# A change to a kernel

A Trainium2 kernel in raw Bass. Each change is traced through the code before it is run; then its result is given, and at the end why.

## The inputs

From the reference program:

~~~python
kernel_name = 'mk_gps_d1_gnn_r8_030bc3'
~~~

The reference program's inputs, by name, type and shape:

~~~text
x: float32 [3750, 256]
src: int32 [60000]
dst: int32 [60000]
edge_type_8: int32 [60000]
L0_gnn_conv_weights: float32 [8, 4, 256, 64]
L0_gnn_attn_l: float32 [8, 4, 64]
L0_gnn_attn_r: float32 [8, 4, 64]
L0_gnn_h_bias: float32 [256]
L0_mix_w_qkv: float32 [256, 768]
L0_mix_b_qkv: float32 [768]
L0_mix_kln_g: float32 [32]
L0_mix_kln_b: float32 [32]
L0_mix_vln_g: float32 [32]
L0_mix_vln_b: float32 [32]
L0_mix_w1: float32 [256, 256]
L0_mix_b1: float32 [256]
L0_mix_w2: float32 [256, 256]
L0_mix_b2: float32 [256]
L0_ffn_attention_mask: float32 [8, 1, 1, 512]
L0_ffn_wr: float32 [256, 1]
L0_ffn_br: float32 [1]
L0_ffn_w1: float32 [256, 1024]
L0_ffn_b1: float32 [1024]
L0_ffn_w2: float32 [1024, 256]
L0_ffn_b2: float32 [256]
~~~

## The kernel

This version passes the check below. Parts that the changes do not touch are left out, as marked.

~~~python
from contextlib import ExitStack
import concourse.bass as bass
from concourse import mybir
F32 = mybir.dt.float32
BF16 = mybir.dt.bfloat16
I32 = mybir.dt.int32
ALU = mybir.AluOpType
ACT = mybir.ActivationFunctionType
AX = mybir.AxisListType
SUM = bass.bass_isa.ReduceOp.add
N, D = 3750, 256
P = 125
W = N // P
K = D // 128
R, H, HD = 8, 4, 64
HC = HD + 1
ROW = H * HC
E = 60000
J = 8
CH = P * J
NC = E // CH
PIECES = 3
U = 4
# ... lines 24 to 27 left out
BLK = 3
# ... lines 29 to 33 left out
PARTS = ((0, 112), (112, P))
ROUNDS = ((25, 0), (18, 0), (12, 1), (6, 1), (0, 1))
def wait(eng, signal, value):
    if not isinstance(value, int) or value > 0:
        eng.wait_ge(signal, value)
class Steps:
    def __init__(self, eng, counter, settle=None):
        self.eng, self.counter, self.base, self.k, self.settle = eng, counter, 0, 0, settle
    def at(self, base):
        self.base, self.k = base, 0
    def __call__(self, ins):
        self.k += 1
        ins.then_inc(self.counter, 1)
        self.eng.wait_ge(self.counter, self.base + self.k)
        if self.settle and not isinstance(self.base, int):
            self.settle(self.eng)
# ... lines 50 to 52 left out
def graph_layer(nc, a, out):
    with ExitStack() as ctx:
        def sb(name, shape, dt=F32):
            return ctx.enter_context(nc.sbuf_tensor(name, shape, dt))
        def sem(name):
# ... lines 58 to 63 stand in the diff
        acc = sb("acc", [128, W, ROW])
        ring = sb("ring", [128, U, J, ROW])
# ... lines 66 to 68 left out
        wer = sb("wer", [128, K, R * H])
# ... lines 70 to 79 left out
        ident = sb("ident", [128, 128])
        headmask = sb("headmask", [128, 128])
        ones = sb("ones", [128, 128])
        iota = sb("iota", [128, P])
        nodecol = sb("nodecol", [128, W])
        wbase = sb("wbase", [128, W])
# ... lines 86 to 89 left out
        epsc = sb("epsc", [128, 1])
# ... lines 91 to 98 stand in the diff
        penA = penAZ[:, :, 0, :]
# ... lines 100 to 110 stand in the diff
        pcolf = sb("pcolf", [128, 1])
        psh = sb("psh", [128, len(ROUNDS)], I32)
# ... lines 113 to 117 left out
        banks = []
# ... lines 119 to 125 left out
        flat_acc = acc[:, :, :].rearrange("p w c -> p (w c)")
        attn_b = [flat_acc[:, i * R * D:(i + 1) * R * D].rearrange("p (q d) -> p q d", d=HD) for i in range(2)]
        attn_prod = flat_acc[:, 2 * R * D:3 * R * D].rearrange("p (q d) -> p q d", d=HD)
        sq = flat_acc[:, 6144:6144 + 2 * D]
# ... lines 130 to 139 stand in the diff
        flat_ring = ring[:, :, :, :].rearrange("p u j c -> p (u j c)")
# ... lines 141 to 146 left out
        def scratch(*shape, parts=128):
            size = 1
            for n in shape:
                size *= n
            taken[0] += size
# ... lines 152 to 161 stand in the diff
        e_cur = scratch(2, H, J)
        cmx = [scratch(4, H, J) for _ in range(2)]
# ... lines 164 to 166 left out
        diff = scratch(2, H, J)
        ex = scratch(U, H, J)
# ... lines 169 to 177 stand in the diff
        wcol, wsel = (spare[:, (H + i) * W:(H + 1 + i) * W] for i in range(2))
# ... lines 179 to 195 left out
        dhot = [arena[:, 2 * CH + i * CH // 2:2 * CH + (i + 1) * CH // 2].bitcast(BF16) for i in range(2)]
        ehot = [words((3 + i) * CH, P, J) for i in range(3)]
# ... lines 198 to 222 left out
        idx_ready = sem("idx_ready")
# ... lines 224 to 233 left out
        kv_done = sem("kv_done")
        er_done = sem("er_done")
        er_out = sem("er_out")
# ... lines 237 to 247 left out
        masks_ready = sem("masks_ready")
# ... lines 249 to 252 left out
        idx_staged = sem("idx_staged")
# ... lines 254 to 258 left out
        er_further = sem("er_further")
# ... lines 260 to 264 left out
        pens_staged = sem("pens_staged")
# ... lines 266 to 275 left out
        diff_ready = sem("diff_ready")
# ... lines 277 to 287 stand in the diff
        kept_further = sem("kept_further")
# ... lines 289 to 312 left out
        def settle(eng):
            eng.sem_inc(settled, 1)
        def chunks(eng, body, windows=False):
            known = []
            def load(c):
                return eng.value_load(hi[0:1, bass.ds(c, 1)], min_val=0, max_val=W - 1)
            def chunk(c, n, u):
                if not windows:
                    return body(c, n, u)
                later = []
                body(c, n, u, known[-5:], lambda: later.append(load(c + 3)))
                known.extend(later)
            if windows:
                known += [None, None, load(0), load(1), load(2)]
            for u in range(U):
                chunk(u, 0, u)
            kept = [eng.alloc_register(f"window{k}_{eng.engine.name}") for k in range(5)] if windows else []
            for reg, value in zip(kept, known[-5:]):
                eng.reg_mov(reg, value)
            with eng.Fori(1, NC // U - 1) as n:
                known = [eng.snap(reg, min_val=0, max_val=W - 1) for reg in kept]
                for u in range(U):
                    chunk(n * U + u, n, u)
                for reg, value in zip(kept, known[-5:]):
                    eng.reg_mov(reg, value)
            known = [eng.snap(reg, min_val=0, max_val=W - 1) for reg in kept]
            for u in range(U):
                chunk(NC - U + u, NC // U - 1, u)
            return known[-5:]
        def ffn_pairs(eng, hidden, rows):
            hidden(0, 0)
            def pair(i, last=False):
# ... lines 345 to 348 left out
                rows(2 * i + 1, 1)
            pair(0)
# ... lines 351 to 356 stand in the diff
                    body(w)
        @block.sync
        def _(sp):
# ... lines 360 to 366 left out
            for at in (0, E + 1):
                sp.dma_start(dst_pad[0:1, at:at + 1], sentinel[:, :]).then_inc(dst_copied, 16)
            for ap, to in ((a["src"], src_t), (a["edge_type_8"], typ_t)):
                sp.dma_start(to[0:P], dram(ap, 0, [[J, P], [CH, NC], [1, J]])).then_inc(idx_loaded, 16)
            sp.wait_ge(dst_copied, 48)
            sp.dma_start(dst10[0:P], dram(dst_pad, 0, [[J, P], [CH, NC], [1, J + 2]])).then_inc(edges_loaded, 16)
            for i, at in enumerate((1, CH)):
                sp.dma_start(dst_ends[i:i + 1, :], dram(dst_pad, at, [[0, 1], [CH, NC]]), allow_slow_non_contiguous=True)\
# ... lines 375 to 380 stand in the diff
                    sp.wait_ge(feat_even_out, 2 * t + 2)
                    sp.wait_ge(feat_odd_out, 2 * t + 2)
                    for p0, p1 in PARTS:
# ... lines 384 to 389 stand in the diff
            sp.wait_ge(feat_odd_done, 2 * W)
            sp.wait_ge(er_done, W)
# ... lines 392 to 402 stand in the diff
                    sp.dma_start(out[bass.ds(b * BN, BN), :].rearrange("(w p) d -> p w d", p=P)[p0:p1],
                                 acc[p0:p1, bass.ds(b * BLK, BLK), 0:D]).then_inc(out_written, 16)
            sp.wait_ge(out_written, 32 * NB)
        @block.gpsimd
        def _(pool):
            own = Steps(pool, pool_step, settle)
# ... lines 409 to 425 left out
            def window_pair(i):
                for u in range(2):
                    t = 2 * i + u
                    rows = x_sb[0:P, bass.ds(t, 1), :].rearrange("p w d -> p (w d)")
# ... lines 430 to 473 left out
        def _(act):
# ... lines 475 to 502 left out
            s.activation(wqT, banks[7].rearrange("p (k n) -> p k n", k=K), ACT.Copy).then_inc(wqT_ready, 1)
# ... lines 504 to 510 stand in the diff
            def feat_even(t, u, q):
                act.wait_ge(feat_even_done, 2 * t + q + 1)
                s.activation(stage[u][0:P, 4 * q:4 * q + 2, :], feat_ps[0][0:P], ACT.Copy).then_inc(feat_even_out, 1)
            def window_pair_act(i, last=False):
                for u in range(2):
                    t = 2 * i + u
                    wait(act, table_written[u], 32 * i)
# ... lines 518 to 529 left out
            window_pair_act(0)
# ... lines 531 to 536 stand in the diff
                    act.wait_ge(mix_h, b * K + k + 1)
                    if k == 0 and (not isinstance(b, int) or b >= 2):
# ... lines 539 to 543 left out
            with act.Fori(1, NB // 2) as i:
# ... lines 545 to 572 stand in the diff
                if not isinstance(c, int) or c >= U:
                    act.wait_ge(scaled_vector, c - U + 1)
                s.activation(ex[0:P, u], diff[0:P, u % 2], ACT.Exp).then_inc(ex_ready, 1)
                act.wait_ge(ex_ready, c + 1)
                for j in range(JV, J):
                    for h in range(H):
                        part = ring[0:P, u, j, h * HC:(h + 1) * HC]
                        s.activation(part, part, ACT.Copy, scale=ex[0:P, u, h, j:j + 1]).then_inc(scaled_scalar, 1)
            def chunk_act(c, n, u, win, load_next):
# ... lines 582 to 585 left out
                s.activation(fac[:, 2:3], fac[:, 1:2], ACT.Exp).then_inc(fac_exp, 1)
                load_next()
                if not isinstance(c, int) or c < NC - U + 1:
                    stage_chunk(c + U - 1, (u + U - 1) % U)
                if not isinstance(c, int) or c >= 2:
                    keep(c - 2, u, win[0], win[1])
            win = chunks(act, chunk_act, windows=True)
            edge_weights(NC - 1, (NC - 1) % U)
            keep(NC - 2, (NC - 2) % U, win[0], win[1])
            keep(NC - 1, (NC - 1) % U, win[1], win[2])
            act.wait_ge(x2_var, 1)
            s.activation(rstd[0:P, :], mv[0:P, :, 1], ACT.Sqrt, bias=epsc[0:P, :]).then_inc(x2_std, 1)
            def y_block(b, u):
                for i in range(BLK):
# ... lines 600 to 628 left out
        def _(pe):
            mm = nc.tensor.matmul
# ... lines 631 to 647 left out
            def window(t, u):
                pe.wait_ge(xnT_ready, t + 1)
                for q in range(R // 2):
                    done, taken = ((feat_even_done, feat_even_out), (feat_odd_done, feat_odd_out))[q % 2]
                    wait(pe, taken, 2 * t + q // 2)
                    for r in range(2):
                        for k in range(K):
# ... lines 655 to 669 stand in the diff
                for hb in range(K):
                    ins = mm(banks[7][:, hb * 128:(hb + 1) * 128], kv_s[0:P, u, hb * 128:(hb + 1) * 128],
# ... lines 672 to 691 left out
            for hb in range(K):
                mm(banks[0][:, hb * D:(hb + 1) * D], kvd[:, hb, :], wqT[:, hb, :], start=(hb == 0), stop=True,
                   skip_group_check=True)
                ins = mm(banks[1][:, hb:hb + 1], kvd[:, hb, :], bq[:, hb:hb + 1], start=(hb == 0), stop=True,
                         skip_group_check=True)
# ... lines 697 to 741 left out
            pe.sem_inc(sum_further, 1)
            def sum_er(c, n, u, lo, up):
                v = u % 2
                wait(pe, carried, 2 * (c - 1))
                pe.wait_ge(pens_staged, c + 1)
                for q in range(2):
                    ins = turn(banks[2 + v][0:4, (2 + q) * P:(3 + q) * P], pens_now[0:P, u, q, :], ident[0:P, 0:P])
# ... lines 749 to 766 stand in the diff
            def turn_tails(c, n, u):
# ... lines 768 to 771 left out
                turn(banks[2 + v][0:4, P:2 * P], runB[v][0:P, :, 0], ident[0:P, 0:P]).then_inc(tails_turned, 1)
            def turn_carry(c, n, u):
# ... lines 774 to 780 stand in the diff
            def spread_fac(c, u):
                pe.wait_ge(facdiag_ready, c + 1)
                pe.wait_ge(diff_ready, c + 1)
                mm(banks[4 + u % 2][:, 2 * H:3 * H], ones[0:4, :], facdiag[:, :], start=True, stop=True,
                   skip_group_check=True).then_inc(fac_spread, 1)
            def place_sums(c, u, lo, up, between=None):
                pe.wait_ge(ehot_first, c + 1)
                pe.wait_ge(scaled_vector, c + 1)
# ... lines 789 to 800 stand in the diff
                    for j in range(J):
                        ins = mm(banks[1][0:P, 0:ROW], ehot[2][0:P, j, :], ring[0:P, u, j, :],
                                 start=(j == 0), stop=(j == J - 1))
                    ins.then_inc(sum_further, 1)
                further(pe, lo, up, sum_of)
# ... lines 806 to 812 stand in the diff
                if not isinstance(c, int) or c >= 1:
                    spread_fac(c - 1, (u - 1) % U)
# ... lines 815 to 817 left out
            first, second = (pe.value_load(hi[0:1, k:k + 1], min_val=0, max_val=W - 1) for k in range(2))
            sum_er(0, 0, 0, first, second)
            win = chunks(pe, chunk_pe, windows=True)
# ... lines 821 to 874 left out
        def _(dve):
# ... lines 876 to 919 left out
            for k in range(K):
                cols = waug[:, k, :, :].rearrange("p r (h c) -> p (r h) c", c=HC)
                for i, to in enumerate((cols[:, :, HD], wer[:, k, :])):
# ... lines 923 to 934 stand in the diff
                if not isinstance(t, int) or t >= 2:
                    dve.wait_ge(xn_turned, t - 1)
                    dve.wait_ge(xn_added, t - 1)
# ... lines 938 to 943 stand in the diff
                    wait(dve, table_written[u], 32 * i)
                    for q in range(2):
                        dve.wait_ge(feat_odd_done, 2 * t + q + 1)
# ... lines 947 to 952 stand in the diff
                    dve.wait_ge(kstd_ready, t + 1)
                    v_.reciprocal(var16[0:P, 1, :], var16[0:P, 1, :]).then_inc(krstd_ready, 1)
                    dve.wait_ge(krstd_ready, t + 1)
                    wait(dve, kv_summed, t)
                    v_.tensor_tensor(kv_s[0:P, u, :].rearrange("p (q d) -> p q d", d=MD),
# ... lines 958 to 965 stand in the diff
                v_.memset(penB[0:P], NEG)
                own(v_.tensor_scalar(pen[0:P], pen[0:P], -1.0, -NEG, ALU.add, ALU.mult))
# ... lines 968 to 976 left out
                own(v_.tensor_copy(pen1[0:P], penZ[0:P, :, 0].unsqueeze(2).to_broadcast([P, NC, H])))
# ... lines 978 to 991 stand in the diff
            window_pair_dve(0)
# ... lines 993 to 1009 left out
            def mix_add(b, u):
                for i in range(BLK):
                    t = b * BLK + i
                    dve.wait_ge(mix_out, t + 1)
                    rows = x_sb[0:P, bass.ds(t, 1), :].rearrange("p w d -> p (w d)")
                    v_.tensor_tensor(rows, rows, banks[4 + (u * BLK + i) % 2][0:P, 0:D], ALU.add).then_inc(mix_added, 1)
            dve.wait_ge(xn_added, W)
# ... lines 1017 to 1037 stand in the diff
                return part.rearrange("p c h j -> p (c h) j") if len(part.shape) == 4 else part.rearrange("p c j -> p (c j)")
            def scores(c, n, u, up):
# ... lines 1040 to 1042 left out
                dve.wait_ge(er_further, up + 1)
# ... lines 1044 to 1059 left out
            def carry(c, n, u):
# ... lines 1061 to 1066 left out
                v_.tensor_tensor_scan(gx[:, v, 1:P + 1], penT[:, v, 0:P], tails[:, 0:P], gx[:, 1 - v, P:P + 1],
                                      ALU.add, ALU.max).then_inc(carried, 1)
                v_.tensor_tensor_scan(reverse(hx[:, v, 0:P]), reverse(penT[:, v, P:2 * P]), reverse(tails[:, P:2 * P]), NEG,
                                      ALU.add, ALU.max).then_inc(carried, 1)
                dve.wait_ge(carried, 2 * (c + 1))
                carry_own(v_.tensor_tensor(fac[:, 0:1], gx[:, v, 0:1], hx[:, v, 0:1], ALU.max))
                v_.tensor_tensor(fac[:, 1:2], gx[:, v, 0:1], fac[:, 0:1], ALU.subtract).then_inc(fac_diff, 1)
# ... lines 1074 to 1080 stand in the diff
                weight_own.at(2 * c)
                dve.wait_ge(carry_back, c + 1)
# ... lines 1083 to 1087 left out
                v_.tensor_tensor(diff[0:P, v], e_cur[0:P, v], peak[0:P], ALU.subtract).then_inc(diff_ready, 1)
            def scale(c, u):
                dve.wait_ge(ex_ready, c + 1)
                part = ring[0:P, u, 0:JV].rearrange("p j (h c) -> p j h c", c=HC)
                v_.tensor_tensor(part, part, ex[0:P, u, :, 0:JV].rearrange("p h j -> p j h").unsqueeze(3)
                                 .to_broadcast([P, JV, H, HC]), ALU.mult).then_inc(scaled_vector, 1)
            def place(c, u):
# ... lines 1095 to 1118 stand in the diff
                if not isinstance(c, int) or c >= 1:
# ... lines 1120 to 1122 left out
                if not isinstance(c, int) or c >= 1:
                    place(c - 1, before)
                    scale(c - 1, before)
# ... lines 1126 to 1144 stand in the diff
            spread_dst(0, 0, 0, first, second)
            win = chunks(dve, chunk_dve, windows=True)
            last = (NC - 1) % U
# ... lines 1148 to 1156 stand in the diff
            x2_own(v_.tensor_scalar(rden_q, heads_of[:, :, HD], 1e-30, None, ALU.max))
            x2_own(v_.reciprocal(rden_q, rden_q))
            with dve.Fori(0, NB) as b:
# ... lines 1160 to 1163 left out
                rows = x_sb[0:P, bass.ds(b * BLK, BLK), :].rearrange("p w (h d) -> p (w h) d", d=HD)
# ... lines 1165 to 1257 left out
~~~

## The check

Each version is built for the chip and then run in the instruction-level simulator with its race detector on. The run must end, and the outputs must be finite and agree with the reference within bounds. A version can fail by a data race, a semaphore race, a deadlock, NaN or inf, wrong values, a read of memory that it has not written, or a refusal by the build. The simulator fills memory that was never written with NaN and refuses most reads of bytes that still belong to an earlier tile.

## Change 1, to the kernel above

~~~diff
--- before.py
+++ after.py
@@ -58,6 +58,8 @@
             return ctx.enter_context(nc.semaphore(name))
         table = nc.dram_tensor("feature_table", (N * R, ROW), F32).ap()
         dst_ends = nc.dram_tensor("dst_of_chunks", (2, NC), I32).ap()
+        attended = nc.dram_tensor("attended", (N + P, ROW), F32).ap()
+        er_table = nc.dram_tensor("dst_scores", (N + P, PIECES * R * H), BF16).ap()
         dst_pad = nc.dram_tensor("dst_padded", (1, E + 2), I32).ap()
         x_sb = sb("x_sb", [128, W, D])
         xnT = sb("xnT", [128, K, N])
@@ -91,8 +93,10 @@
         var16 = sb("var16", [128, 2, 2 * MH])
         xn_t = sb("xn_t", [128, BLK, D])
         xnT_s = sb("xnT_s", [128, 2, K, P])
-        er_sb = sb("er_sb", [128, W * R * H])
-        dstf = sb("dstf", [128, NC, J + 2])
+        er_row = sb("er_row", [128, 3, R * H])
+        er_out_row = sb("er_out_row", [128, 2, PIECES, R * H], BF16)
+        er_now = sb("er_now", [128, 2, PIECES, R * H], BF16)
+        er_far = sb("er_far", [128, PIECES, R * H], BF16)
         row_idx = sb("row_idx", [128, NC, J], I32)
         idx_now = sb("idx_now", [128, U, J], I32)
         penAZ = sb("penAZ", [128, NC, 2, J], BF16)
@@ -100,11 +104,14 @@
         penZ = penAZ[:, :, 1, :]
         pen0 = sb("pen0", [128, NC, H])
         pen1 = sb("pen1", [128, NC, H])
-        dfirstf = sb("dfirstf", [128, NC])
+        first_node = sb("first_node", [1, NC], I32)
         hi = sb("hi", [1, NC + 4], I32)
         sentinel = sb("sentinel", [1, 1], I32)
         fac = sb("fac", [4, 3])
         facdiag = sb("facdiag", [4, 4])
+        dloc = sb("dloc", [128, NC, J])
+        node = sb("node", [128, NC])
+        rowhot = sb("rowhot", [128, NC])
         pens_now = sb("pens_now", [128, U, 2, H])
         fsc = sb("fsc", [128, H])
         pcol = sb("pcol", [128, 1], I32)
@@ -130,10 +137,14 @@
         typ_t = flat_acc[:, 6660:7140].bitcast(I32).rearrange("p (c j) -> p c j", j=J)
         src_t = flat_acc[:, 7140:7620].bitcast(I32).rearrange("p (c j) -> p c j", j=J)
         ends = flat_acc[:, 7620:7620 + 2 * NC].bitcast(I32)
-        dlastf = flat_acc[:, 7740:7740 + NC]
+        endsf = flat_acc[:, 4600:4600 + 2 * NC]
+        spread = flat_acc[:, 4800:4800 + NC]
+        lastrow = flat_acc[:, 4900:4900 + NC + 1]
+        same = flat_acc[:, 5000:5000 + NC + 1]
+        summed = [flat_acc[:, 4000 + i * ROW:4000 + (i + 1) * ROW] for i in range(2)]
         hi_f = flat_acc[:, 3600:3600 + NC + 4]
+        dstf = flat_acc[:, 5100:5100 + NC * (J + 2)].rearrange("p (c j) -> p c j", j=J + 2)
         pen = flat_acc[:, 0:NC * (J + 1)].rearrange("p (c j) -> p c j", j=J + 1)
-        scanp = flat_acc[:, 600:600 + 2 * NC * J].rearrange("p (s c j) -> p s c j", s=2, j=J)
         hi_cmp = flat_acc[:, 1600:1600 + NC * W].rearrange("p (c w) -> p c w", w=W)
         dst10 = xnT[:, 0, 0:NC * (J + 2)].bitcast(I32).rearrange("p (c j) -> p c j", j=J + 2)
         stage = [ring[:, u, :, :] for u in range(2)]
@@ -152,10 +163,9 @@
             part = flat_xnT[0:parts, taken[0] - size:taken[0]]
             names = "abc"[:len(shape)]
             return part.rearrange(f"p ({' '.join(names)}) -> p {' '.join(names)}", **dict(zip(names, shape)))
-        dloc = scratch(NC, J)
         dloc_further = scratch(1, J)
-        eqc = scratch(1, NC)
-        chunk_base = scratch(1, NC)
+        node_further = scratch(1, 1)
+        carry_sel = scratch(2, H)
         ersel = scratch(J, H, R)
         er_e = scratch(J, H)
         score = scratch(H, J)
@@ -169,9 +179,6 @@
         penT = scratch(2, 2 * P, parts=4)
         gx = scratch(2, P + 1, parts=4)
         hx = scratch(2, P + 1, parts=4)
-        er_rest = scratch(2, W * R * H)
-        er_pieces = scratch(PIECES, W * R * H // 2 ).rearrange("p a b -> p (a b)").bitcast(BF16)\
-            .rearrange("p (a b) -> p a b", a=PIECES)
         wst = flat_ring[0:1, 2 * FC * BN:2 * FC * BN + 2 * BN].rearrange("p (u n) -> p u n", u=2)
         spare = flat_ring[:, 2 * FC * BN + 2 * BN:]
         rden = spare[:, 0:W * H].rearrange("p (w h) -> p w h", h=H)
@@ -277,11 +284,20 @@
         ex_ready = sem("ex_ready")
         scaled_vector = sem("scaled_vector")
         scaled_scalar = sem("scaled_scalar")
-        place_step = sem("place_step")
+        spread_step = sem("spread_step")
         place_further_step = sem("place_further_step")
         ehot_first = sem("ehot_first")
         ehot_further = sem("ehot_further")
-        acc_rescaled = sem("acc_rescaled")
+        carry_ready = sem("carry_ready")
+        er_far_loaded = sem("er_far_loaded")
+        er_now_loaded = [sem(f"er_now_loaded{v}") for v in range(2)]
+        er_step = sem("er_step")
+        er_split = sem("er_split")
+        er_written = [sem(f"er_written{u}") for u in range(2)]
+        zeros_ready = sem("zeros_ready")
+        zeroed = sem("zeroed")
+        sums_written = sem("sums_written")
+        sums_loaded = [sem(f"sums_loaded{g}") for g in range(3)]
         sum_first = sem("sum_first")
         sum_further = sem("sum_further")
         kept_first = sem("kept_first")
@@ -351,6 +367,9 @@
             with eng.Fori(1, NB // 2 - 1) as i:
                 pair(i)
             pair(NB // 2 - 1, last=True)
+        def within(eng, reg, value, most):
+            eng.reg_mov(reg, value)
+            return eng.snap(reg, min_val=0, max_val=most)
         def further(eng, lo, up, body):
             with eng.If(lo < up):
                 with eng.Fori(lo + 1, up + 1) as w:
@@ -375,6 +394,10 @@
                   .then_inc(first_copied, 16)
             sp.wait_ge(first_copied, 32)
             sp.dma_start(ends[0:P], dram(dst_ends, 0, [[0, P], [1, 2 * NC]])).then_inc(edges_loaded, 16)
+            sp.wait_ge(zeros_ready, 1)
+            sp.dma_start(attended.rearrange("(p i) c -> p i c", p=P),
+                         summed[0][0:P].unsqueeze(1).to_broadcast([P, (N + P) // P, ROW])).then_inc(zeroed, 16)
+            sp.dma_start(er_table[N:N + P, :], summed[0][0:P, 0:PIECES * R * H // 2].bitcast(BF16)).then_inc(zeroed, 16)
             def write_table(i):
                 for u in range(2):
                     t = 2 * i + u
@@ -384,6 +407,9 @@
                         sp.dma_start(
                             table[bass.ds(t * P * R + p0 * R, (p1 - p0) * R), :].rearrange("(p r) c -> p r c", r=R),
                             stage[u][p0:p1]).then_inc(table_written[u], 16)
+                    sp.wait_ge(er_split, t + 1)
+                    sp.dma_start(er_table[bass.ds(t * P, P), :], er_out_row[0:P, u].rearrange("p q r -> p (q r)"))\
+                      .then_inc(er_written[u], 16)
             with sp.Fori(0, W // 2) as i:
                 write_table(i)
             sp.wait_ge(feat_even_done, 2 * W)
@@ -392,11 +418,54 @@
             sp.dma_start(w1f, a["L0_ffn_w1"].rearrange("(k p) f -> p k f", p=128)).then_inc(ffnw_loaded, 16)
             sp.dma_start(w2f, a["L0_ffn_w2"].rearrange("(f p) n -> p f n", p=128)).then_inc(ffnw_loaded, 16)
             sp.wait_ge(mix_added, W)
-            def load_dst_row(c, n, u):
+            sp.wait_ge(masks_ready, 1)
+            sp.wait_ge(zeroed, 32)
+            for u in range(2):
+                sp.wait_ge(er_written[u], 16 * (W // 2))
+            spare_sp = sp.alloc_register("spare_sp")
+            def first_of(c):
+                return sp.value_load(first_node[0:1, bass.ds(c, 1)], min_val=0, max_val=N - 1)
+            def spans_of(c):
+                return (sp.value_load(hi[0:1, bass.ds(c + i, 1)], min_val=0, max_val=W - 1) for i in range(2))
+            def load_chunk(c, u):
                 wait(sp, scores_done, c - 1)
                 sp.dma_start(dst_row[u % 2], dram(dst_pad, c * CH + 1, [[0, 128], [1, CH]]))\
                   .then_inc(dst_row_loaded[u % 2], 16)
-            chunks(sp, load_dst_row)
+                node0 = first_of(c)
+                sp.dma_start(er_now[0:P, u % 2].rearrange("p q r -> p (q r)"), er_table[bass.ds(node0, P), :])\
+                  .then_inc(er_now_loaded[u % 2], 16)
+                lo, up = spans_of(c)
+                def load_further(w):
+                    sp.wait_ge(er_further, w)
+                    sp.dma_start(er_far[0:P].rearrange("p q r -> p (q r)"), er_table[bass.ds(within(sp, spare_sp, node0 + (w - lo) * P, N - 1), P), :])\
+                      .then_inc(er_far_loaded, 16)
+                further(sp, lo, up, load_further)
+            def store_chunk(c, u):
+                node0 = first_of(c)
+                lo, up = spans_of(c)
+                sp.wait_ge(kept_first, c + 1)
+                if not isinstance(c, int) or c >= 1:
+                    sp.wait_ge(sums_written, 16 * (c + lo))
+                sp.dma_start(attended[bass.ds(node0, P), :], summed[u % 2][0:P]).then_inc(sums_written, 16)
+                def store_further(w):
+                    sp.wait_ge(kept_further, w + 1)
+                    sp.wait_ge(sums_written, 16 * (c + w))
+                    sp.dma_start(attended[bass.ds(within(sp, spare_sp, node0 + (w - lo) * P, N - 1), P), :], summed[u % 2][0:P]).then_inc(sums_written, 16)
+                further(sp, lo, up, store_further)
+            def chunk_sp(c, n, u):
+                load_chunk(c, u)
+                if not isinstance(c, int) or c >= U:
+                    store_chunk(c - U, u)
+            chunks(sp, chunk_sp)
+            for u in range(U):
+                store_chunk(NC - U + u, u)
+            all_further = sp.value_load(hi[0:1, NC:NC + 1], min_val=0, max_val=W - 1)
+            sp.wait_ge(sums_written, 16 * (all_further + NC))
+            for g in range(3):
+                for p0, p1 in PARTS:
+                    sp.dma_start(acc[p0:p1, 10 * g:10 * g + 10, :],
+                                 attended[0:N, :].rearrange("(w p) c -> p w c", p=P)[p0:p1, 10 * g:10 * g + 10, :])\
+                      .then_inc(sums_loaded[g], 16)
             with sp.Fori(0, NB) as b:
                 sp.wait_ge(rows_done, b * BLK + BLK)
                 for p0, p1 in PARTS:
@@ -504,7 +573,7 @@
             def turned(t, u):
                 act.wait_ge(xn_turned, t + 1)
                 if not isinstance(t, int) or t >= 2:
-                    act.wait_ge(er_done, t - 1)
+                    act.wait_ge(kv_done, t - 1)
                     act.wait_ge(xnT_kept, t - 1)
                 s.activation(xnT_s[:, u, :, :], banks[u][:, 0:K * P].rearrange("p (k n) -> p k n", k=K),
                              ACT.Copy).then_inc(xnT_ready, 1)
@@ -531,6 +600,16 @@
             with act.Fori(1, W // 2 - 1) as i:
                 window_pair_act(i)
             window_pair_act(W // 2 - 1, last=True)
+            def stage_chunk(c, u):
+                s.activation(idx_now[0:P, u, :], row_idx[0:P, bass.ds(c, 1), :].rearrange("p c j -> p (c j)"), ACT.Copy)\
+                 .then_inc(idx_staged, 1)
+                for q, p in enumerate((pen0, pen1)):
+                    ins = s.activation(pens_now[0:P, u, q, :], p[0:P, bass.ds(c, 1), :].rearrange("p c h -> p (c h)"), ACT.Copy)
+                ins.then_inc(pens_staged, 1)
+            act.wait_ge(idx_ready, 1)
+            act.wait_ge(masks_ready, 1)
+            for c in range(U - 1):
+                stage_chunk(c, c)
             act.wait_ge(fold_ready, 4)
             def mix_hidden(b, u):
                 for k in range(K):
@@ -545,28 +624,20 @@
                 for u in range(2):
                     mix_hidden(2 * i + u, u)
             act.sem_inc(kept_further, 1)
-            def stage_chunk(c, u):
-                s.activation(idx_now[0:P, u, :], row_idx[0:P, bass.ds(c, 1), :].rearrange("p c j -> p (c j)"), ACT.Copy)\
-                 .then_inc(idx_staged, 1)
-                for q, p in enumerate((pen0, pen1)):
-                    ins = s.activation(pens_now[0:P, u, q, :], p[0:P, bass.ds(c, 1), :].rearrange("p c h -> p (c h)"), ACT.Copy)
-                ins.then_inc(pens_staged, 1)
-            act.wait_ge(idx_ready, 1)
-            act.wait_ge(masks_ready, 1)
-            for c in range(U - 1):
-                stage_chunk(c, c)
+            act.wait_ge(zeroed, 16)
             def copy_pens(c, n, u):
                 act.wait_ge(pens_turned, c + 1)
                 wait(act, carried, 2 * (c - 1))
                 s.activation(penT[:, u % 2, :], banks[2 + u % 2][0:4, 2 * P:4 * P], ACT.Copy).then_inc(pens_copied, 1)
             def keep(c, u, lo, up):
                 act.wait_ge(sum_first, c + 1)
-                s.activation(acc[0:P, bass.ds(lo, 1), :].rearrange("p w c -> p (w c)"), banks[6 + u % 2][0:P, 0:ROW], ACT.Copy)\
-                 .then_inc(kept_first, 1)
+                if not isinstance(c, int) or c >= 2:
+                    act.wait_ge(sums_written, 16 * (c - 1 + lo))
+                s.activation(summed[u % 2][0:P], banks[6 + u % 2][0:P, 0:ROW], ACT.Copy).then_inc(kept_first, 1)
                 def keep_further(w):
                     act.wait_ge(sum_further, w + 1)
-                    s.activation(acc[0:P, bass.ds(w, 1), :].rearrange("p w c -> p (w c)"), banks[1][0:P, 0:ROW],
-                                 ACT.Copy).then_inc(kept_further, 1)
+                    act.wait_ge(sums_written, 16 * (c + w))
+                    s.activation(summed[u % 2][0:P], banks[1][0:P, 0:ROW], ACT.Copy).then_inc(kept_further, 1)
                 further(act, lo, up, keep_further)
             def edge_weights(c, u):
                 act.wait_ge(diff_ready, c + 1)
@@ -655,15 +726,15 @@
                             ins = mm(feat_ps[q % 2][0:P, r, :], xnT_s[:, u, k, :], waug[:, k, 2 * q + r, :],
                                      start=(k == 0), stop=(k == K - 1))
                     ins.then_inc(done, 1)
+                for k in range(K):
+                    ins = mm(banks[u][0:P, 256:256 + R * H], xnT_s[:, u, k, :], wer[:, k, :],
+                             start=(k == 0), stop=(k == K - 1))
+                ins.then_inc(er_done, 1)
                 wait(pe, kv_normed, t)
                 mm(banks[6][0:P, :], ones[0:1, 0:P], bkv[:, :], start=True, stop=False)
                 for k in range(K):
                     ins = mm(banks[6][0:P, :], xnT_s[:, u, k, :], wkv[:, k, :], start=False, stop=(k == K - 1))
                 ins.then_inc(kv_done, 1)
-                for k in range(K):
-                    ins = mm(banks[u][0:P, 256:256 + R * H], xnT_s[:, u, k, :], wer[:, k, :],
-                             start=(k == 0), stop=(k == K - 1))
-                ins.then_inc(er_done, 1)
             def sum_kv(t, u, first=False, last=False):
                 if not first:
                     pe.wait_ge(kv_scaled, t + 1)
@@ -749,18 +820,20 @@
                 ins.then_inc(pens_turned, 1)
                 wait(pe, scores_done, c)
                 pe.wait_ge(dhot_first, c + 1)
+                pe.wait_ge(er_now_loaded[v], 16 * (n * (U // 2) + u // 2 + 1))
                 for j in range(J):
                     for q in range(PIECES):
                         ins = mm(banks[0][0:P, j * R * H:(j + 1) * R * H], dhot[0][0:P, j * P:(j + 1) * P],
-                                 er_pieces[0:P, q, bass.ds(lo * (R * H), R * H)],
+                                 er_now[0:P, v, q, :],
                                  start=(j == 0 and q == 0), stop=True, skip_group_check=True)
                 ins.then_inc(er_first, 1)
                 def er_of(w):
                     pe.wait_ge(dhot_further, w)
+                    pe.wait_ge(er_far_loaded, 16 * w)
                     for j in range(J):
                         for q in range(PIECES):
                             ins = mm(banks[0][0:P, j * R * H:(j + 1) * R * H], dhot[1][0:P, j * P:(j + 1) * P],
-                                     er_pieces[0:P, q, bass.ds(w * (R * H), R * H)],
+                                     er_far[0:P, q, :],
                                      start=False, stop=True, skip_group_check=True)
                     ins.then_inc(er_further, 1)
                 further(pe, lo, up, er_of)
@@ -774,7 +847,7 @@
                 v = u % 2
                 pe.wait_ge(carried, 2 * (c + 1))
                 wait(pe, diff_ready, c - 1)
-                wait(pe, acc_rescaled, c - 1)
+                wait(pe, carry_ready, c - 1)
                 settle(pe)
                 turn(banks[4 + v][0:P, 0:H], gx[:, v, 0:P], ident[0:4, 0:4])
                 turn(banks[4 + v][0:P, H:2 * H], hx[:, v, 1:P + 1], ident[0:4, 0:4]).then_inc(carry_back, 1)
@@ -789,12 +862,17 @@
                 pe.wait_ge(scaled_scalar, (J - JV) * H * (c + 1))
                 wait(pe, kept_first, c - 1)
                 for j in range(J):
-                    mm(banks[6 + u % 2][0:P, 0:ROW], ehot[u % 2][0:P, j, :], ring[0:P, u, j, :], start=(j == 0), stop=False)
+                    mm(banks[6 + u % 2][0:P, 0:ROW], ehot[u % 2][0:P, j, :], ring[0:P, u, j, :], start=(j == 0), stop=True,
+                       skip_group_check=True)
                     if between and j == J // 2:
                         between()
-                pe.wait_ge(acc_rescaled, c + 1)
-                mm(banks[6 + u % 2][0:P, 0:ROW], ident[0:P, 0:P], acc[0:P, bass.ds(lo, 1), :].rearrange("p w c -> p (w c)"),
-                   start=False, stop=True).then_inc(sum_first, 1)
+                pe.wait_ge(carry_ready, c + 1)
+                wait(pe, kept_first, c)
+                pe.wait_ge(kept_further, lo + 1)
+                for h in range(H):
+                    ins = mm(banks[6 + u % 2][0:1, h * HC:(h + 1) * HC], carry_sel[0:P, u % 2, h:h + 1],
+                             summed[1 - u % 2][0:P, h * HC:(h + 1) * HC], start=False, stop=True, skip_group_check=True)
+                ins.then_inc(sum_first, 1)
                 def sum_of(w):
                     pe.wait_ge(ehot_further, w)
                     pe.wait_ge(kept_further, w)
@@ -806,7 +884,7 @@
             def chunk_pe(c, n, u, win, load_next):
                 turn_tails(c, n, u)
                 if not isinstance(c, int) or c < NC - 1:
-                    sum_er(c + 1, n, (u + 1) % U, win[3], win[4])
+                    sum_er(c + 1, n + (u + 1) // U, (u + 1) % U, win[3], win[4])
                 def carry_and_load():
                     turn_carry(c, n, u)
                     load_next()
@@ -923,12 +1001,14 @@
                     own(v_.tensor_tensor(attn_prod, cols[:, :, 0:HD], attn_b[i], ALU.mult))
                     own(v_.tensor_reduce(to, attn_prod, AX.X, ALU.add))
             dve.sem_inc(weights_ready, 1)
+            v_.memset(summed[0][0:P], 0.0)
+            v_.memset(summed[1][0:P], 0.0).then_inc(zeros_ready, 1)
             dve.wait_ge(idx_loaded, 32)
             v_.scalar_tensor_tensor(row_idx[0:P], src_t[0:P], float(R), typ_t[0:P], ALU.mult, ALU.add).then_inc(idx_ready, 1)
             dve.wait_ge(edges_loaded, 32)
             own(v_.tensor_copy(dstf[0:P], dst10[0:P]))
-            v_.tensor_copy(dfirstf[0:P, :], ends[0:P, 0:NC])
-            own(v_.tensor_copy(dlastf[0:P], ends[0:P, NC:2 * NC]))
+            v_.tensor_copy(first_node[:, :], ends[0:1, 0:NC])
+            own(v_.tensor_copy(endsf[0:P], ends[0:P]))
             dve.wait_ge(std_ready, 1)
             own(v_.reciprocal(rstd[0:P, :], rstd[0:P, :]))
             def normalise(t, u):
@@ -938,6 +1018,7 @@
                 v_.tensor_scalar(xn_t[0:P, u, :], x_sb[0:P, bass.ds(t, 1), :].rearrange("p w d -> p (w d)"),
                                  mv[0:P, bass.ds(t, 1), 0:1].rearrange("p w o -> p (w o)"), rstd[0:P, bass.ds(t, 1)],
                                  ALU.subtract, ALU.mult).then_inc(xn_ready, 1)
+            er_own = Steps(dve, er_step, settle)
             def window_pair_dve(i, last=False):
                 for u in range(2):
                     t = 2 * i + u
@@ -947,6 +1028,15 @@
                         v_.tensor_copy(stage[u][0:P, 4 * q + 2:4 * q + 4, :], feat_ps[1][0:P]).then_inc(feat_odd_out, 1)
                     if not last:
                         normalise(t + 2, u)
+                    dve.wait_ge(er_done, t + 1)
+                    v_.tensor_copy(er_row[0:P, 0, :], banks[u][0:P, 256:256 + R * H]).then_inc(er_out, 1)
+                    dve.wait_ge(er_out, t + 1)
+                    wait(dve, er_written[u], 16 * i)
+                    er_own.at(4 * t)
+                    for q in range(PIECES - 1):
+                        er_own(v_.tensor_copy(er_out_row[0:P, u, q, :], er_row[0:P, q, :]))
+                        er_own(v_.tensor_tensor(er_row[0:P, q + 1, :], er_row[0:P, q, :], er_out_row[0:P, u, q, :], ALU.subtract))
+                    v_.tensor_copy(er_out_row[0:P, u, PIECES - 1, :], er_row[0:P, PIECES - 1, :]).then_inc(er_split, 1)
                     dve.wait_ge(sq_ready, t + 1)
                     v_.tensor_reduce(var16[0:P, 0, :], sq[0:P].rearrange("p (q d) -> p q d", d=MD), AX.X, ALU.add)\
                       .then_inc(kvar_ready, 1)
@@ -958,8 +1048,6 @@
                                      banks[6][0:P, :].rearrange("p (q d) -> p q d", d=MD),
                                      var16[0:P, 1, :].unsqueeze(2).to_broadcast([P, 2 * MH, MD]), ALU.mult)\
                       .then_inc(kv_normed, 1)
-                    dve.wait_ge(er_done, t + 1)
-                    v_.tensor_copy(er_sb[0:P, bass.ds(t * (R * H), R * H)], banks[u][0:P, 256:256 + R * H]).then_inc(er_out, 1)
             def prepare_edges():
                 own(v_.tensor_tensor(pen[0:P], dstf[0:P, :, 1:J + 2], dstf[0:P, :, 0:J + 1], ALU.is_equal))
                 v_.memset(penF[0:P], NEG)
@@ -978,14 +1066,24 @@
                 own(v_.tensor_tensor(rel_hot[0:P].rearrange("p c j r -> p (c j) r"),
                                      typ_t[0:P].rearrange("p c j -> p (c j)").unsqueeze(2).to_broadcast([P, NC * J, R]),
                                      iota[0:P, 0:R].unsqueeze(1).to_broadcast([P, NC * J, R]), ALU.is_equal))
-                own(v_.tensor_tensor(hi_cmp[0:P], dlastf[0:P].unsqueeze(2).to_broadcast([P, NC, W]),
+                first, last = endsf[0:P, 0:NC], endsf[0:P, NC:2 * NC]
+                own(v_.tensor_tensor(spread[0:P], last, first, ALU.subtract))
+                own(v_.tensor_tensor(hi_cmp[0:P], spread[0:P].unsqueeze(2).to_broadcast([P, NC, W]),
                                      wbase[0:P, :].unsqueeze(1).to_broadcast([P, NC, W]), ALU.is_ge))
-                own(v_.tensor_reduce(hi_f[0:P, 1:NC + 1], hi_cmp[0:P], AX.X, ALU.add))
-                own(v_.tensor_scalar(hi_f[0:P, 1:NC + 1], hi_f[0:P, 1:NC + 1], -1.0, None, ALU.add))
+                own(v_.tensor_reduce(lastrow[0:P, 1:], hi_cmp[0:P], AX.X, ALU.add))
+                own(v_.tensor_scalar(lastrow[0:P, 1:], lastrow[0:P, 1:], -1.0, None, ALU.add))
                 v_.memset(hi_f[0:P, 0:1], 0.0)
-                own(v_.memset(hi_f[0:P, NC:NC + 4], float(W - 1)))
-                v_.tensor_copy(hi[:, :], hi_f[0:1, :])
-                own(v_.memset(acc[0:P, 0, :], 0.0))
+                own(v_.tensor_tensor_scan(hi_f[0:P, 1:NC + 1], ones[0:P, 0:NC], lastrow[0:P, 1:], 0.0, ALU.mult, ALU.add))
+                v_.tensor_copy(hi_f[0:P, NC + 1:], hi_f[0:P, NC:NC + 1].to_broadcast([P, 3]))
+                own(v_.scalar_tensor_tensor(lastrow[0:P, 1:], lastrow[0:P, 1:], -float(P), spread[0:P], ALU.mult, ALU.add))
+                v_.memset(same[0:P, 0:1], 0.0)
+                v_.memset(lastrow[0:P, 0:1], -1.0)
+                own(v_.tensor_tensor(same[0:P, 1:NC], endsf[0:P, 1:NC], endsf[0:P, NC:2 * NC - 1], ALU.is_equal))
+                own(v_.scalar_tensor_tensor(rowhot[0:P, :], lastrow[0:P, 0:NC], pcolf[0:P, :], same[0:P, 0:NC],
+                                            ALU.is_equal, ALU.mult))
+                v_.tensor_scalar(node[0:P, :], first, pcolf[0:P, :], None, ALU.add)
+                v_.tensor_tensor(dloc[0:P], dstf[0:P, :, 1:J + 1], first.unsqueeze(2).to_broadcast([P, NC, J]), ALU.subtract)
+                own(v_.tensor_copy(hi[:, :], hi_f[0:1, :]))
                 dve.sem_inc(masks_ready, 1)
             for u in range(2):
                 normalise(u, u)
@@ -1017,21 +1115,25 @@
             with dve.Fori(0, NB // 2) as i:
                 for u in range(2):
                     mix_add(2 * i + u, u)
+            spread_own = Steps(dve, spread_step)
+            spare_dve = dve.alloc_register("spare_dve")
             def spread_dst(c, n, u, lo, up):
                 edges = dst_row[u % 2][0:P].rearrange("n (p j) -> n j p", j=J)
                 dve.wait_ge(dst_row_loaded[u % 2], 16 * (n * (U // 2) + u // 2 + 1))
                 wait(dve, er_first, c)
-                v_.tensor_scalar(dhot[0][0:P].rearrange("n (j p) -> n j p", j=J), edges, nodecol[0:P, bass.ds(lo, 1)], None,
+                v_.tensor_scalar(dhot[0][0:P].rearrange("n (j p) -> n j p", j=J), edges, node[0:P, bass.ds(c, 1)], None,
                                  ALU.is_equal).then_inc(dhot_first, 1)
                 def spread_window(w):
                     dve.wait_ge(er_further, w)
-                    v_.tensor_scalar(dhot[1][0:P].rearrange("n (j p) -> n j p", j=J), edges, nodecol[0:P, bass.ds(w, 1)],
+                    spread_own.at(w - 1)
+                    spread_own(v_.tensor_tensor(node_further[0:P, 0, :], node[0:P, bass.ds(c, 1)],
+                                                wbase[0:P, bass.ds(within(dve, spare_dve, w - lo, W - 1), 1)], ALU.add))
+                    v_.tensor_scalar(dhot[1][0:P].rearrange("n (j p) -> n j p", j=J), edges, node_further[0:P, 0, :],
                                      None, ALU.is_equal).then_inc(dhot_further, 1)
                 further(dve, lo, up, spread_window)
             score_own = Steps(dve, score_step)
             carry_own = Steps(dve, carry_step)
             weight_own = Steps(dve, weight_step)
-            place_own = Steps(dve, place_step)
             place_further_own = Steps(dve, place_further_step)
             def now(of, c):
                 part = of[0:P, bass.ds(c, 1)]
@@ -1074,7 +1176,7 @@
             def spread_factors(c):
                 dve.wait_ge(fac_exp, c + 1)
                 wait(dve, fac_spread, c)
-                v_.scalar_tensor_tensor(facdiag[:, :], ident[0:4, 0:4], fac[:, 2:3], ident[0:4, 0:4], ALU.mult, ALU.subtract)\
+                v_.tensor_scalar(facdiag[:, :], ident[0:4, 0:4], fac[:, 2:3], None, ALU.mult)\
                   .then_inc(facdiag_ready, 1)
             def weights(c, u):
                 v = u % 2
@@ -1095,24 +1197,20 @@
                 wait(dve, sum_first, c - 1)
                 v_.tensor_tensor(ehot[u % 2][0:P], iota[0:P, :].unsqueeze(1).to_broadcast([P, J, P]),
                                  now(dloc, c).unsqueeze(2).to_broadcast([P, J, P]), ALU.is_equal).then_inc(ehot_first, 1)
-            def rescale(c, u, lo, up):
-                place_own.at(c)
+            def hand_on(c, u, lo, up):
                 dve.wait_ge(fac_spread, c + 1)
-                place_own(v_.tensor_scalar(fsc[0:P, :], banks[4 + u % 2][0:P, 2 * H:3 * H],
-                                           eqc[0:P, 0, bass.ds(c, 1)], 1.0, ALU.mult, ALU.add))
-                wait(dve, kept_first, c)
-                dve.wait_ge(kept_further, lo + 1)
-                rows = acc[0:P, bass.ds(lo, 1), :].rearrange("p w (h c) -> p (w h) c", c=HC)
-                v_.tensor_tensor(rows, rows, fsc[0:P, :].unsqueeze(2).to_broadcast([P, H, HC]), ALU.mult)\
-                  .then_inc(acc_rescaled, 1)
-                def place_window(w):
+                wait(dve, sum_first, c - 1)
+                v_.tensor_scalar(carry_sel[0:P, u % 2, :], banks[4 + u % 2][0:P, 2 * H:3 * H], rowhot[0:P, bass.ds(c, 1)],
+                                 None, ALU.mult).then_inc(carry_ready, 1)
+                def place_span(w):
                     place_further_own.at(w - 1)
-                    place_further_own(v_.tensor_scalar(dloc_further[0:P, 0, :], now(dstf, c)[:, 1:J + 1], wbase[0:P, bass.ds(w, 1)], None, ALU.subtract))
+                    place_further_own(v_.tensor_scalar(dloc_further[0:P, 0, :], now(dloc, c), wbase[0:P, bass.ds(within(dve, spare_dve, w - lo, W - 1), 1)],
+                                                       None, ALU.subtract))
                     dve.wait_ge(sum_further, w)
                     v_.tensor_tensor(ehot[2][0:P], iota[0:P, :].unsqueeze(1).to_broadcast([P, J, P]),
                                      dloc_further[0:P, 0, :].unsqueeze(2).to_broadcast([P, J, P]), ALU.is_equal)\
                       .then_inc(ehot_further, 1)
-                further(dve, lo, up, place_window)
+                further(dve, lo, up, place_span)
             def chunk_dve(c, n, u, win, load_next):
                 before = (u - 1) % U
                 scores(c, n, u, win[3])
@@ -1126,19 +1224,8 @@
                 load_next()
                 carry(c, n, u)
                 if not isinstance(c, int) or c >= 1:
-                    rescale(c - 1, before, win[1], win[2])
+                    hand_on(c - 1, before, win[1], win[2])
                 spread_factors(c)
-            dve.wait_ge(er_out, W)
-            rest = er_sb[0:P, :]
-            for q in range(PIECES):
-                own(v_.tensor_copy(er_pieces[0:P, q, :], rest))
-                if q < PIECES - 1:
-                    own(v_.tensor_tensor(er_rest[0:P, q, :], rest, er_pieces[0:P, q, :], ALU.subtract))
-                    rest = er_rest[0:P, q, :]
-            own(v_.tensor_scalar(chunk_base[0:P, 0, :], hi_f[0:P, 0:NC], float(P), None, ALU.mult))
-            v_.tensor_tensor(dloc[0:P], dstf[0:P, :, 1:J + 1],
-                             chunk_base[0:P, 0, :].unsqueeze(2).to_broadcast([P, NC, J]), ALU.subtract)
-            v_.scalar_tensor_tensor(eqc[0:P, 0, :], chunk_base[0:P, 0, :], pcolf[0:P, :], dfirstf[0:P, :], ALU.add, ALU.is_equal)
             v_.memset(gx[:, 1, P:P + 1], NEG)
             own(v_.memset(hx[:, :, P:P + 1], NEG))
             first, second = (dve.value_load(hi[0:1, k:k + 1], min_val=0, max_val=W - 1) for k in range(2))
@@ -1148,9 +1235,9 @@
             weights(NC - 1, last)
             place(NC - 1, last)
             scale(NC - 1, last)
-            rescale(NC - 1, last, win[1], win[2])
-            dve.wait_ge(kept_first, NC)
-            dve.wait_ge(kept_further, W)
+            hand_on(NC - 1, last, win[1], win[2])
+            for g in range(3):
+                dve.wait_ge(sums_loaded[g], 32)
             heads_of = flat_acc[0:P, :].rearrange("p (q c) -> p q c", c=HC)
             rden_q = rden[0:P].rearrange("p w h -> p (w h)")
             x2_own = Steps(dve, x2_step, settle)
~~~

### Trace

1. The hunks, in order.
 - DRAM `attended` and `er_table` are added.
 - SBUF `er_sb`, `dstf`, `dfirstf` go. `er_row`, `er_out_row`, `er_now`, `er_far`, `first_node`, `dloc`, `node`, `rowhot` come in.
 - Views in `flat_acc` change: `summed`, `endsf`, `spread`, `lastrow`, `same`, `dstf`. `scanp` goes.
 - Scratch: `carry_sel` and `node_further` replace `eqc`, `chunk_base`, `er_rest`, `er_pieces`.
 - Semaphores: `zeroed`, `sums_written`, `sums_loaded`, `er_written`, `er_now_loaded`, `er_far_loaded`, `carry_ready` and others.
 - `within` is added. SP zero-fills, writes `er_table`, loads per chunk, stores sums and reloads `acc`.
 - ACT: `turned` waits on `kv_done`, `stage_chunk` moves ahead of the mix, `keep` writes `summed`.
 - PE: the er matmul moves before kv, `sum_er` reads `er_now`/`er_far`, and `place_sums` adds a carry matmul.
 - DVE: splits er rows, computes spans, `spread_dst` and `hand_on`, and waits on `sums_loaded`.

2. Space and overlap. Removed are 3840+2400+240 bytes per partition. Added are about 384+384+384+192+240+1920+240+240 and some padding, so SBUF shrinks. In `flat_acc`, `summed` is 4000–4519, `endsf` 4600–4719, `spread` 4800–4859, `lastrow` 4900–4960, `same` 5000–5060, `dstf` 5100–5699. `attn_b` and `attn_prod` cover 0–6143, but the last `own(v_.tensor_reduce(...))` is waited for before the memsets. `hi_cmp` ends at 3399 and `hi_f` at 3663. No printed view collides.

3. Span arithmetic. `lastrow` becomes floor((last-first)/125), and the scan with ones gives `hi[c+1]` = `hi[c]` + spans. The floors sum to at most 3749/125, which is 29, within `max_val=W - 1`. At chunk c, `win` is `hi[c-2..c+2]`. `keep(c-2, win[0], win[1])`, `hand_on(c-1, win[1], win[2])` and `sum_er(c+1, win[3], win[4])` therefore match. The largest index loaded is NC+2 of NC+4.

4. er rows. `er_own.at(4 * t)` matches four counted steps per window. `er_out_row[u]` is rewritten only after `er_written[u]` reaches 16*i, and the next DMA follows `er_split`, so at most one increment per parity is pending. SP waits for 16*15 on both before reading `er_table`. `turned` now waits for `kv_done`, which PE issues after the er matmul; the Trainium skill's TensorE page says matmuls complete in program order, so the reads of `xnT_s` are covered.

5. `er_now` loads. PE waits for `16 * (n * (U // 2) + u // 2 + 1)`. For c=0 that is 16 on slot 0. For chunk 4, called from chunk 3 with n+1=1, u=0, it is 48 on slot 0, after chunks 0, 2 and 4. The load for c waits for `scores_done` c-1, so chunk c-2 has been consumed. This also orders successive increments on each parity.

6. Stores. Before chunk c there are c+`hi[c]` stores, and `store_chunk` waits for `16 * (c + lo)`, so exactly one is in flight. A further store waits for 16*(c+w), which is (c+1)+(w-1) stores. `keep(c)` waits for 16*(c-1+hi[c]), which covers every store of chunk c-2. Does this hang? With no spans, store c-2 sits in SP trip c+2, behind `scores_done` c+1, which needs scores of chunk c only. DVE has finished them before `keep(c)` at ACT trip c+2. For c=NC-1 the tail loop of `store_chunk` serves it. Two or more further spans in one chunk could starve SP. At 1000 edges a chunk the average is 62.5 nodes, under one 125-row span, so this path is unlikely.

7. Carry. Does PE read the right rows? `wait(pe, kept_first, c)` and `kept_further >= lo + 1` put the previous chunk's last kept window in `summed[1 - u % 2]`. For c=0 it is the memset zeros, and `rowhot` is zero because `same[0]` is zero. The output is `[0:1, 65]` per head, accumulated with start=False on columns whose bits the j matmuls set. `facdiag` now carries fac itself instead of fac minus one, matching the move from in-place rescaling to addition. `carry_sel` slot reuse waits for `sum_first` c-1, which covers chunk c-2.

8. Row overlap in `attended`. A store covers node0..node0+124, with zeros past its last node. The next chunk starts at or after that last node and overwrites, with its carry included. 3875 rows divide as 125*31 for the zero fill. Writes are serial. The reload waits for all stores, and each `sums_loaded[g]` is awaited at its full 32.

9. The zero fill. SP issues two DMAs back to back: the fill of `attended` `.then_inc(zeroed, 16)`, and the fill of `er_table` rows N.. `.then_inc(zeroed, 16)`. No wait lies between them. SP later does `sp.wait_ge(zeroed, 32)`, the full total. ACT does `act.wait_ge(zeroed, 16)` after the mix. Which increments meet 16? The Trainium skill's DMA page states that completion is not FIFO per issuing engine, and that two DMAs sharing one semaphore can fill a partial count between them. So 16 can come from the first DMA, the second, or a mixture.

10. Is ACT ordered after both completions some other way at that wait? ACT came through `masks_ready`, `fold_ready` and `mix_h`. The printed waits on `zeroed` are SP's and ACT's alone, and SP's sits after `mix_added` with no earlier signal back to ACT. So the wait stands alone with two unordered increments outstanding.

11. Does the data suffer from it? `keep(0)` writes `summed[0]`, which both fills read. `keep(0)` needs `sum_first`, which rests on scores of chunk 0, hence on `er_now_loaded`, which SP issues after `zeroed` 32. The bytes are therefore safe; only the wait is ambiguous.

12. Remaining places. `stage_chunk` before the mix needs `masks_ready`, and lets gathers start sooner. The call of `prepare_edges` and the pool's gather waits are left out, so neither a hang nor a ring clash can be shown. `node`, `dloc` and `first_node` are written before `own(v_.tensor_copy(hi...))`, then `masks_ready`.

13. Weighing: values, stores and space close. The `zeroed` wait at 16 is present on every schedule and can be met by different DMA increments. The forecast is a semaphore race, with the doubt that the detector may treat two DMAs of one queue as ordered.

Verdict before the run: it fails with a semaphore race (chance of passing: 38 in 100).

### Result

The version failed with a semaphore race.

~~~text
SemaphoreRace: Activation (I-2706) waits for semaphore $194 zeroed >= 16, which can be met by SP (I-71) (incremented it to 16) and also by SP (I-72) (incremented it to 32): on hardware the wait may pass after either.
~~~

## Trying a fix

Step 9 found it: SP's two fills, I-71 and I-72, each add 16 to `zeroed` without an order between them, while Activation's I-2706, `act.wait_ge(zeroed, 16)`, takes either. The repair waits for the total, 32, as SP's own `sp.wait_ge(zeroed, 32)` does.

~~~diff
--- before.py
+++ after.py
@@ -625,5 +625,5 @@
                     mix_hidden(2 * i + u, u)
             act.sem_inc(kept_further, 1)
-            act.wait_ge(zeroed, 16)
+            act.wait_ge(zeroed, 32)
             def copy_pens(c, n, u):
                 act.wait_ge(pens_turned, c + 1)
~~~

At 32 the wait counts both fills, and no third increment exists. Both fills read `summed[0]`, so the wait now also covers every reader before `keep` writes it. No new deadlock arises, because SP issues both before its table loop. Stores, `er_written` and the `er_now` loads appear serial by their printed waits. Left-out gather and preparation lines, or a fault hidden behind the first, remain the doubt. Chance of passing: 77 in 100.

The patched version passed the check.

The pass confirms that waiting for 32 removes the ambiguity and that no second fault shows in the checked run; the patched version was not run on a chip. The patch cures the fault and keeps the whole change. It gives up only ACT's chance to go on after one fill. The printed code shows no other wait on `zeroed` below its total. The left-out gather and preparation lines, named as a doubt in the forecast, brought no failure.

## Why change 1 failed

The deciding rule is on the Trainium skill's DMA page: two DMAs in flight on one semaphore can fill a partial count between them, so only the full total shows that both have landed. Before the change there was no `zeroed`, and `keep` wrote `acc`, which no fill read.

In the printed code no bytes are shown at risk. PE's `sum_er(0, 0, 0, first, second)` waits for `er_now_loaded[0]`, which is raised by a load that SP issues only after `sp.wait_ge(zeroed, 32)`. PE issues it ahead of the matmuls that raise `sum_first`, on which `keep(0)` waits. No run on a chip is shown.

The trace in hindsight. The forecast of a semaphore race was right. Steps 9 and 10 decided it and hold; step 11 rightly found the bytes safe. Step 11 reaches `er_now_loaded` through the scores, partly left out, but PE's printed queue order gives the same result. Step 6's remark on long chunks rests on left-out PE lines and an average of 62.5 nodes; neither the failing run nor the pass of the patched version shows that such a chunk was exercised. Step 12 likewise rests on left-out lines. The first result settles step 13's doubt: the detector does not order the completion increments of these two DMAs, though SP issues both.

To carry over. When a change lets several DMAs raise one semaphore without a wait between them, check every engine's wait on it: a value that counts some of those DMAs but not all can be met by different ones of them, even when they come from one queue. An increment that the wait does not count is safe where it is ordered after the wait or after the increments that the wait counts.
